# A change to a kernel

A Trainium2 kernel in raw Bass for eight cores. Each change is traced through the code before it is run; then its result is given, and at the end why.

## The inputs

From the reference program:

~~~python
kernel_name = 'mk_sandwich_d1_jaxref_1024_46088b'
def setup_inputs(seed: int = 0):
    np.random.seed(seed)
    _w = jnp.asarray
    def _L0_attn_setup():
        import jax, jax.numpy as jnp
        import numpy as np
        HIDDEN = 1024
        N_HEADS = 16
        HEAD_DIM = HIDDEN // N_HEADS
        WINDOW = 256
        HALF_W = WINDOW // 2
        GLOBAL_TOKENS = (0,)
        def _longformer_mask(seq_len: int) -> jnp.ndarray:
            idx = jnp.arange(seq_len)
            mask = jnp.abs(idx[:, None] - idx[None, :]) <= HALF_W
            for g in GLOBAL_TOKENS:
                if 0 <= g < seq_len:
                    mask = mask.at[g, :].set(True)
                    mask = mask.at[:, g].set(True)
            return mask
        key = jax.random.key(seed)
        ks = jax.random.split(key, 5)
        B, S = (1, 4096)
        scale = 0.02
        return {'x': jax.random.normal(ks[0], (B, S, HIDDEN), dtype=jnp.float32), 'Wq': jax.random.normal(ks[1], (HIDDEN, HIDDEN), dtype=jnp.float32) * scale, 'Wk': jax.random.normal(ks[2], (HIDDEN, HIDDEN), dtype=jnp.float32) * scale, 'Wv': jax.random.normal(ks[3], (HIDDEN, HIDDEN), dtype=jnp.float32) * scale, 'Wo': jax.random.normal(ks[4], (HIDDEN, HIDDEN), dtype=jnp.float32) * scale}
    _L0_attn_in = _L0_attn_setup()
    def _L0_ffn_setup():
        import jax, jax.numpy as jnp
        import numpy as np
        HIDDEN = 1024
        INNER = 4096
        def _weight_quant(w):
            scale = 1.0 / jnp.clip(jnp.mean(jnp.abs(w)), 1e-05)
            wq = jnp.clip(jnp.round(w * scale), -1.0, 1.0) / scale
            return w + jax.lax.stop_gradient(wq - w)
        def _act_quant(x):
            scale = 127.0 / jnp.clip(jnp.max(jnp.abs(x), axis=-1, keepdims=True), 1e-05)
            xq = jnp.clip(jnp.round(x * scale), -128.0, 127.0) / scale
            return x + jax.lax.stop_gradient(xq - x)
        def _bitlinear(x, w):
            return jnp.einsum('bsi,oi->bso', _act_quant(x), _weight_quant(w))
        key = jax.random.key(seed)
        k0, k1, k2, k3 = jax.random.split(key, 4)
        x = jax.random.normal(k0, (4, 2048, HIDDEN), dtype=jnp.float32)
        w_gate = jax.random.normal(k1, (INNER, HIDDEN), dtype=jnp.float32) / np.sqrt(HIDDEN)
        w_up = jax.random.normal(k2, (INNER, HIDDEN), dtype=jnp.float32) / np.sqrt(HIDDEN)
        w_down = jax.random.normal(k3, (HIDDEN, INNER), dtype=jnp.float32) / np.sqrt(INNER)
        return {'x': x, 'w_gate': w_gate, 'w_up': w_up, 'w_down': w_down}
    _L0_ffn_in = _L0_ffn_setup()
    _d = {
        "L0_attn_x": _L0_attn_in["x"],
        "L0_attn_Wq": _L0_attn_in["Wq"],
        "L0_attn_Wk": _L0_attn_in["Wk"],
        "L0_attn_Wv": _L0_attn_in["Wv"],
        "L0_attn_Wo": _L0_attn_in["Wo"],
        "L0_ffn_w_gate": _L0_ffn_in["w_gate"],
        "L0_ffn_w_up": _L0_ffn_in["w_up"],
        "L0_ffn_w_down": _L0_ffn_in["w_down"],
    }
    _x0 = _d["L0_attn_x"]
    _d["L0_attn_x"] = jax.random.normal(jax.random.fold_in(jax.random.key(seed), 1), (32, 2048, 1024), dtype=_x0.dtype)
    del _x0
    return _d
~~~

## The kernel

This version passes the check below. Parts that the changes do not touch are left out, as marked.

~~~python
import numpy as np
from contextlib import ExitStack
import concourse.bass as bass
import concourse.mybir as mybir
from concourse.bass_utils import run_bass_kernel_spmd
F32 = mybir.dt.float32
BF16 = mybir.dt.bfloat16
FP16 = mybir.dt.float16
FP8 = mybir.dt.float8e4
I32 = mybir.dt.int32
AF = mybir.ActivationFunctionType
ALU = mybir.AluOpType
AX = mybir.AxisListType
NCORES = 8
NSEQ = 4
S = 2048
NT = 16
NTILE = NSEQ * NT
H = 1024
HC = 8
NH = 16
INNER = 4096
IC = 32
ICB = 8
EPS = 1e-5
NW = 3
EXPOFF = -12.0
MAGIC = 1536.0
MAGIC23 = 12582912.0
FFN_DIMS = [(H, INNER), (H, INNER), (INNER, H)]
ATT = 5
FIRST = -5
LAST = NTILE + ATT + 1
VP = 132
VW = 8 * VP
def key_tiles(T):
    t = T % NT
    return [(c, T + c - 1) for c in range(3) if 0 <= t + c - 1 < NT]
def is_tile(i):
    return 0 <= i < NTILE
# ... lines 41 to 50 left out
                continue
            mi = terns[0][0] if terns else None
            if terns and mi in ready and p > ready[mi] and (k % 2 == 0 or not sums):
                jobs[p, u] = ("tern",) + terns.pop(0)
            elif sums:
                jobs[p, u] = ("abs",) + sums.pop(0)
                if jobs[p, u][2] == 31:
                    ready[jobs[p, u][1]] = p + 1
                    means[p + 1] = jobs[p, u][1]
            elif terns and mi in ready and p > ready[mi]:
                jobs[p, u] = ("tern",) + terns.pop(0)
            else:
                continue
            k += 1
    return jobs, means
class Plan:
    def __init__(self):
        self.fill = {}
        self.n = 0
        self.jobs, self.means = ffn_jobs()
        self.job_no = {key: k for k, key in enumerate(sorted(self.jobs))}
        self.job_at = sorted(self.jobs)
        self.terns = {}
        for key in self.job_at:
            if self.jobs[key][0] == "tern":
                self.terns[key] = len(self.terns)
        for p in range(FIRST, LAST + 1):
            for u in range(4):
                self.unit(p, u)
    def take(self, *key):
        self.fill[key] = self.n
        self.n += 1
    def unit(self, p, u):
        T = p - ATT
        if u == 0:
            if is_tile(T) and T % NT >= 2:
                self.take("s0", T)
        if u != 1 and is_tile(T) and T % NT == 1:
            self.take("vb", T // NT, max(u - 1, 0))
        if u == 1 and is_tile(T - 1):
            self.take("o", T - 1, 0)
            self.take("o", T - 1, 1)
        if u == 2 and is_tile(T):
            self.take("q0s", T)
        if u == 2 and is_tile(p + 4):
            self.take("x", p + 4, 0)
        if u == 3 and is_tile(T):
            self.take("q0a", T)
        if u == 3 and is_tile(p + 4):
            self.take("x", p + 4, 1)
        if is_tile(p):
            self.take("qk", p // 4, 4 * (p % 4) + u)
        if u < 2 and is_tile(p):
            self.take("v", p, u)
        if u >= 2 and is_tile(T - 1):
            self.take("wo", T - 1, u - 2)
        if u >= 2 and T == NTILE:
            self.take("wo", "first", u - 2)
        if u == 3 and p in self.means:
            self.take("mean", self.means[p])
class Kern:
    pass
def dma_slot(name, k, slots):
    return name + str((k - 1) % slots), 16 * ((k - 1) // slots + 1)
def k_col(i):
    return 512 * (i // 4 % 3) + 128 * (i % 4)
def q_col(i):
    return 512 * (i // 4 % 2) + 128 * (i % 4)
def bank(h, n):
    return h.work[n % NW]
def tensor_a(t_, h):
    sem, fill = h.sem, h.plan.fill
    seen = set()
    def take(n):
        if n >= NW:
            t_.wait_ge(sem["empty" + str(n % NW)], n // NW)
    def evicted(key):
        if key not in seen:
            seen.add(key)
            n = fill[key]
            t_.wait_ge(sem["empty" + str(n % NW)], n // NW + 1)
    def scores(T, u):
        U = 4 * T + u
        if U > 0:
            t_.wait_ge(sem["exped"], U)
        for c, i in key_tiles(T):
            for oc in range(8):
                evicted(("qk", i // 4, oc))
        for oc in range(8, 16):
            evicted(("qk", T // 4, oc))
        tiles = dict(key_tiles(T))
        order = [(2 * pr + e, c) for pr in range(2) for c in tiles for e in range(2)]
        for j, c in order:
            hc, p0 = (4 * u + j) // 2, 64 * (j % 2)
            kc = 1536 * hc + k_col(tiles[c])
            qc = 1024 * hc + q_col(T)
            o = 1024 * (j % 2) + 384 * (j // 2) + 128 * c
            mm = t_.matmul(h.S[:, o:o + 128],
                           h.KT[p0:p0 + 64, kc:kc + 128], h.QT[p0:p0 + 64, qc:qc + 128],
                           start=True, stop=True)
        mm.then_inc(sem["scored"], 1)
    def values(T, u):
        U = 4 * T + u
        glob = T % NT >= 2
        if U > 0:
            t_.wait_ge(sem["normed"], U)
        for _, i in key_tiles(T):
            evicted(("v", i, 0))
            evicted(("v", i, 1))
        if glob:
            for c in range(3):
                evicted(("vb", T // NT, c))
            evicted(("s0", T))
        t_.wait_ge(sem["masked"], U + 1)
        A = h.A[U % 2]
        tiles = key_tiles(T)
        for pr in range(2):
            for e in range(2):
                v0 = VP * (2 * u + pr) + 1 + 65 * e
                out = h.AV[:, 130 * pr + 65 * e:130 * pr + 65 * (e + 1)]
                if glob:
                    t_.matmul(out, h.A0[T % 2][:], h.V0bd[:, v0:v0 + 65], start=True, stop=False)
                for c, i in tiles:
                    a0 = 768 * e + 384 * pr + 128 * c
                    vi = VW * (i % 8) + v0
                    mm = t_.matmul(out, A[:, a0:a0 + 128], h.Vt[:, vi:vi + 65],
                                   start=(not glob and c == tiles[0][0]),
                                   stop=(c == tiles[-1][0]))
        mm.then_inc(sem["valued"], 1)
    def flip(key, src):
        n = fill[key]
        take(n)
        for j in range(4):
            mm = t_.matmul(bank(h, n)[:, 128 * j:128 * (j + 1)],
                           src[:, 128 * j:128 * (j + 1)], h.Ib[:], start=True, stop=True)
        mm.then_inc(sem["fill"], 1)
    def mini_scores(T):
        n = fill["q0s", T]
        t_.wait_ge(sem["q0bd"], T // NT + 1)
        take(n)
        for hc in range(HC):
            kc = 1536 * hc + k_col(T)
            mm = t_.matmul(bank(h, n)[:, 0:16], h.KT[:, kc:kc + 128],
                           h.Q0bd[:, 16 * hc:16 * (hc + 1)],
                           start=(hc == 0), stop=(hc == HC - 1))
        mm.then_inc(sem["fill"], 1)
    def mini_values(T):
        n = fill["q0a", T]
        evicted(("q0s", T))
        take(n)
        for hc in range(HC):
            o = VW * (T % 8) + VP * hc + 2
            t_.matmul(bank(h, n)[:, 2 * hc:2 * hc + 2], h.Vt[:, o:o + 128],
                      h.Aq0[:, 2 * hc:2 * hc + 2], start=True, stop=True)
        t_.matmul(bank(h, n)[:, 16:32], h.onesb[:], h.Aq0[:], start=True,
                  stop=True).then_inc(sem["fill"], 1)
    t_.wait_ge(sem["consts"], 1)
    for p in range(FIRST, LAST + 1):
        T = p - ATT
        for u in range(4):
            if is_tile(T):
                scores(T, u)
            if u == 0 and is_tile(T) and T % NT >= 2:
                n = fill["s0", T]
                t_.wait_ge(sem["k0bd"], T // NT + 1)
                take(n)
                for hc in range(HC):
                    qc = 1024 * hc + q_col(T)
                    mm = t_.matmul(bank(h, n)[:, 0:128], h.K0bd[:, 128 * hc:128 * (hc + 1)],
                                   h.QT[:, qc:qc + 128], start=(hc == 0),
                                   stop=(hc == HC - 1))
                mm.then_inc(sem["fill"], 1)
            if u != 1 and is_tile(T) and T % NT == 1:
                s, c = T // NT, max(u - 1, 0)
                evicted(("v", NT * s, 0))
                evicted(("v", NT * s, 1))
                n = fill["vb", s, c]
                w = min(512, VW - 512 * c)
                o = VW * (NT * s % 8) + 512 * c
                take(n)
                t_.matmul(bank(h, n)[:, 0:w], h.row0[:], h.Vt[:, o:o + w], start=True,
                          stop=True).then_inc(sem["fill"], 1)
            if u == 1 and is_tile(T - 1):
                t_.wait_ge(sem["normed"], 4 * T)
                for g in range(2):
                    flip(("o", T - 1, g), h.AO[:, 512 * g:512 * (g + 1)])
            if u == 2 and is_tile(T):
                mini_scores(T)
            if u == 3 and is_tile(T):
                mini_values(T)
            if u >= 2 and is_tile(p + 4):
                t_.wait_ge(sem["xhat"], p + 5)
                flip(("x", p + 4, u - 2), h.xh[(p + 4) % 2][:, 512 * (u - 2):512 * (u - 1)])
            if is_tile(p):
                m = p // 4
                for i in range(4 * m, 4 * m + 4):
                    evicted(("x", i, 0))
                    evicted(("x", i, 1))
                c = 4 * (p % 4) + u
                n = fill["qk", m, c]
                w, ld = (h.wkT, "wkld") if c < 8 else (h.wqT, "wqld")
                if m == 0:
                    t_.wait_ge(sem[ld + str(c % 8 // 4)], 16)
                take(n)
                for kc in range(HC):
                    mm = t_.matmul(bank(h, n)[:],
                                   w[:, H * kc + 128 * (c % 8):H * kc + 128 * (c % 8 + 1)],
                                   h.xhT[m % 2][:, 512 * kc:512 * (kc + 1)],
                                   start=(kc == 0), stop=(kc == HC - 1))
                mm.then_inc(sem["fill"], 1)
            if u > 0 and is_tile(T):
                values(T, u - 1)
            if u == 0 and is_tile(T - 1):
                values(T - 1, 3)
            if u < 2 and is_tile(p):
                n = fill["v", p, u]
                if p == 0:
                    t_.wait_ge(sem["wvld" + str(u)], 16)
                take(n)
                for kc in range(HC):
                    x0 = 512 * kc + 128 * (p % 4)
                    mm = t_.matmul(bank(h, n)[:], h.xhT[p // 4 % 2][:, x0:x0 + 128],
                                   h.wvT[:, H * kc + 512 * u:H * kc + 512 * (u + 1)],
                                   start=(kc == 0), stop=(kc == HC - 1))
                mm.then_inc(sem["fill"], 1)
            if u >= 2 and is_tile(T - 1):
                evicted(("o", T - 1, 0))
                evicted(("o", T - 1, 1))
                n = fill["wo", T - 1, u - 2]
                if T == 1:
                    t_.wait_ge(sem["wold" + str(u - 2)], 16)
                take(n)
                for hc in range(HC):
                    mm = t_.matmul(bank(h, n)[:], h.AOT[:, 128 * hc:128 * (hc + 1)],
                                   h.woT[:, H * hc + 512 * (u - 2):H * hc + 512 * (u - 1)],
                                   start=(hc == 0), stop=(hc == HC - 1))
                mm.then_inc(sem["fill"], 1)
            if u >= 2 and T == NTILE:
                n = fill["wo", "first", u - 2]
                t_.wait_ge(sem["ao0"], 2 * NSEQ)
                take(n)
                for hc in range(HC):
                    mm = t_.matmul(bank(h, n)[0:4, :], h.AO0T[:, 4 * hc:4 * (hc + 1)],
                                   h.woT[:, H * hc + 512 * (u - 2):H * hc + 512 * (u - 1)],
                                   start=(hc == 0), stop=(hc == HC - 1))
                mm.then_inc(sem["fill"], 1)
            if u == 3 and p in h.plan.means:
                mi = h.plan.means[p]
                n = fill["mean", mi]
                t_.wait_ge(sem["sabs"], mi + 1)
                take(n)
                t_.matmul(bank(h, n)[:, 0:1], h.onesf32[:], h.sabs1[mi][:], start=True,
                          stop=True).then_inc(sem["fill"], 1)
def vector_a(v, h):
    sem, fill = h.sem, h.plan.fill
    step = 0
    def then(instr):
        nonlocal step
        step += 1
        instr.then_inc(sem["v_step"], 1)
        v.wait_ge(sem["v_step"], step)
    def filled(key):
        n = fill[key]
        v.wait_ge(sem["fill"], n + 1)
        return bank(h, n), sem["empty" + str(n % NW)]
    def stats_x(j):
        q = h.statsA[j % 2]
        ld, val = dma_slot("xld", j + 1, 3)
        v.wait_ge(sem[ld], val)
        v.bn_stats(q[:, 0:6], h.xt[j % 3][:, 0:512])
        then(v.bn_stats(q[:, 6:12], h.xt[j % 3][:, 512:1024]))
        v.bn_aggr(q[:, 12:14], q[:, 0:12]).then_inc(sem["var1"], 1)
    def norm_x(j):
        q = h.statsA[j % 2]
        v.wait_ge(sem["rstd1"], j + 1)
        if j >= 2:
            v.wait_ge(sem["fill"], fill["x", j - 2, 1] + 1)
        v.tensor_scalar(h.xh[j % 2][:], h.xt[j % 3][:], q[:, 12:13], q[:, 15:16],
                        ALU.subtract, ALU.mult).then_inc(sem["xhat"], 1)
    def stats_o(k, key, rows, pj, q):
        for g in range(2):
            n = fill["wo", key, g]
            v.wait_ge(sem["empty" + str(n % NW)], n // NW + 1)
        v.bn_stats(q[0:rows, 0:6], pj[0:rows, 0:512])
        then(v.bn_stats(q[0:rows, 6:12], pj[0:rows, 512:1024]))
        v.bn_aggr(q[0:rows, 12:14], q[0:rows, 0:12]).then_inc(sem["var2"], 1)
    def norm_o(k, rows, pj, q):
        v.wait_ge(sem["rstd2"], k + 1)
        v.tensor_scalar(pj[0:rows, :], pj[0:rows, :], q[0:rows, 12:13], q[0:rows, 15:16],
                        ALU.subtract, ALU.mult).then_inc(sem["y"], 1)
    def mask(T, u):
        U = 4 * T + u
        a = h.A[U % 2].rearrange("p (h c k) -> p h c k", c=3, k=128)
        m = (h.mask1 if T % NT == 1 else h.mask).rearrange("p (c k) -> p c k", k=128)
        v.wait_ge(sem["exped"], U + 1)
        if T % NT == 0:
            a, m = a[:, :, 2:3, :], m[:, 1:2, :]
        elif T % NT == NT - 1:
            a, m = a[:, :, 0:1, :], m[:, 0:1, :]
        else:
            a = a[:, :, 0:3:2, :]
        v.tensor_tensor(a, a, m.unsqueeze(1).broadcast_to(list(a.shape)),
                        ALU.mult).then_inc(sem["masked"], 1)
    def norm_av(T, u):
        U = 4 * T + u
        v.wait_ge(sem["valued"], U + 1)
        av = h.AV[:, 0:260].rearrange("p (a b) -> p a b", b=130)
        rc = h.rec[U % 2].rearrange("p (a e) -> p a e", e=2)
        then(v.reciprocal(rc, av[:, :, 0:130:129]))
        v.tensor_tensor(
            h.AO[:, 256 * u:256 * (u + 1)].rearrange("p (a e d) -> p a e d", e=2, d=64),
            av[:, :, 1:129].rearrange("p a (e d) -> p a e d", d=64),
            rc.unsqueeze(3).broadcast_to([128, 2, 2, 64]), ALU.mult,
        ).then_inc(sem["normed"], 1)
    def first_rows(s):
        for e in range(2):
            n = fill["qk", 4 * s, 15]
            v.wait_ge(sem["empty" + str(n % NW)], n // NW + 1)
            if s > 0:
                v.wait_ge(sem["fill"], fill["q0s", NT * s - 1] + 1)
            r = slice(64 * e, 64 * (e + 1))
            q0 = q_col(NT * s)
            cp = v.tensor_copy(h.Q0bd[r, e:e + 127:18], h.QT[r, q0:q0 + 7 * 1024 + 1:1024])
        cp.then_inc(sem["q0bd"], 1)
    def first_keys(s):
        n = fill["qk", 4 * s, 7]
        v.wait_ge(sem["empty" + str(n % NW)], n // NW + 1)
        if s > 0:
            v.wait_ge(sem["fill"], fill["s0", NT * s - 1] + 1)
        for e in range(2):
            r = slice(64 * e, 64 * (e + 1))
            k0 = k_col(NT * s)
            cp = v.tensor_copy(h.K0bd[r, e:e + 911:130], h.KT[r, k0:k0 + 7 * 1536 + 1:1536])
        cp.then_inc(sem["k0bd"], 1)
    def first_values(s, c):
        w = min(512, VW - 512 * c)
        ps, empty = filled(("vb", s, c))
        if s > 0:
            v.wait_ge(sem["valued"], 4 * NT * s)
        v.tensor_tensor(h.V0bd[:, 512 * c:512 * c + w], ps[:, 0:w],
                        h.blocks[:, 512 * c:512 * c + w], ALU.mult).then_inc(empty, 1)
    def mini_sum(T):
        ps, empty = filled(("q0a", T))
        if T % NT == 0:
            v.tensor_copy(h.acc0[:], ps[:, 0:32]).then_inc(empty, 1)
        else:
            v.tensor_tensor(h.acc0[:], h.acc0[:], ps[:, 0:32], ALU.add).then_inc(empty, 1)
        n = fill["q0a", T]
        v.wait_ge(empty, n // NW + 1)
        if T % NT == NT - 1:
            s = T // NT
            then(v.reciprocal(h.acc0[:, 16:32], h.acc0[:, 16:32]))
            for e in range(2):
                r = slice(64 * e, 64 * (e + 1))
                v.tensor_tensor(h.AO0T[r, s:s + 29:4], h.acc0[r, e:16:2],
                                h.acc0[r, 16 + e:32:2], ALU.mult).then_inc(sem["ao0"], 1)
            v.wait_ge(sem["ao0"], 2 * (s + 1))
    v.wait_ge(sem["consts"], 1)
    for p in range(FIRST, LAST + 1):
        T = p - ATT
        for u in range(4):
            if u == 0:
                if is_tile(T - 2):
                    stats_o(T - 2, T - 2, 128, h.pj[T % 2], h.statsB[T % 2])
                if is_tile(p + 5):
                    stats_x(p + 5)
                if is_tile(T) and T % NT == 0:
                    first_rows(T // NT)
                if is_tile(T) and T % NT == 1:
                    first_keys(T // NT)
            if u != 1 and is_tile(T) and T % NT == 1:
                first_values(T // NT, max(u - 1, 0))
            if u == 1:
                if is_tile(T - 1):
                    for g in range(2):
                        ps, empty = filled(("o", T - 1, g))
                        v.tensor_copy(h.AOT[:, 512 * g:512 * (g + 1)],
                                      ps[:]).then_inc(empty, 1)
                if is_tile(T - 2):
                    norm_o(T - 2, 128, h.pj[T % 2], h.statsB[T % 2])
            if u >= 2 and is_tile(p + 4):
                j, g = p + 4, u - 2
                ps, empty = filled(("x", j, g))
                v.tensor_copy(
                    h.xhT[j // 4 % 2].rearrange("p (kc i c) -> p kc i c", i=4, c=128)[
                        :, 4 * g:4 * g + 4, j % 4, :],
                    ps.rearrange("p (j c) -> p j c", c=128)).then_inc(empty, 1)
            if u == 2 and is_tile(p + 5):
                norm_x(p + 5)
            if u == 3 and p in h.plan.means:
                mi = h.plan.means[p]
                v.wait_ge(sem["abs"], 32 * (mi + 1))
                v.reduce_sum(h.sabs1[mi][:], h.sabs[mi][:], AX.X).then_inc(sem["sabs"], 1)
            if is_tile(T):
                mask(T, u)
            if u == 3 and is_tile(T):
                mini_sum(T)
            if u > 0 and is_tile(T):
                norm_av(T, u - 1)
            if u == 0 and is_tile(T - 1):
                norm_av(T - 1, 3)
            if u < 2 and is_tile(p):
                ps, empty = filled(("v", p, u))
                o = VW * (p % 8) + VP * 4 * u
                v.tensor_copy(
                    h.Vt[:, o:o + 4 * VP].rearrange("p (a b) -> p a b", b=VP)[:, :, 2:130],
                    ps.rearrange("p (a b) -> p a b", b=128)).then_inc(empty, 1)
            if u == 3 and p in h.plan.means:
                mi = h.plan.means[p]
                ps, empty = filled(("mean", mi))
                v.tensor_scalar(h.dqb[mi][:], ps[:, 0:1], 1.0 / (INNER * H), 1e-5, ALU.mult,
                                ALU.max).then_inc(empty, 1)
                v.wait_ge(empty, fill["mean", mi] // NW + 1)
                v.reciprocal(h.wsb[mi][:], h.dqb[mi][:]).then_inc(sem["wscale"], 1)
        if T == NTILE + 1:
            stats_o(NTILE, "first", 4, h.pj0, h.statsA[0])
            norm_o(NTILE, 4, h.pj0, h.statsA[0])
    h.v_step_a = step
def scalar_a(s_, h):
    sem, fill = h.sem, h.plan.fill
    step = 0
    def rstd(q, rows, var, k, done):
        nonlocal step
        s_.wait_ge(sem[var], k + 1)
        step += 1
        s_.activation(q[0:rows, 14:15], q[0:rows, 13:14], AF.Ln,
                      bias=h.c_eps[0:rows, :]).then_inc(sem["s_step"], 1)
        s_.wait_ge(sem["s_step"], step)
        s_.activation(q[0:rows, 15:16], q[0:rows, 14:15], AF.Exp,
                      scale=-0.5).then_inc(sem[done], 1)
    def exps(T, u):
        U = 4 * T + u
        s_.wait_ge(sem["scored"], U + 1)
        a = h.A[U % 2].rearrange("p (e c) -> p e c", e=2)
        ps = h.S.rearrange("p (e c) -> p e c", e=2)[:, :, 0:768]
        if T % NT in (0, NT - 1):
            c = 128 if T % NT == 0 else 0
            a = a.rearrange("p e (h c) -> p e h c", h=2)[:, :, :, c:c + 256]
            ps = ps.rearrange("p e (h c) -> p e h c", h=2)[:, :, :, c:c + 256]
        s_.activation(a, ps, AF.Exp, bias=h.cm12[:]).then_inc(sem["exped"], 1)
    def evict_o(key, k, g, rows, pj):
        n = fill["wo", key, g]
        s_.wait_ge(sem["fill"], n + 1)
        if k >= 2:
            s_.wait_ge(sem["x1"], k - 1)
        s_.activation(pj[0:rows, 512 * g:512 * (g + 1)], bank(h, n)[0:rows, :], AF.Identity,
                      bias=h.czero[0:rows, :]).then_inc(sem["empty" + str(n % NW)], 1)
    s_.wait_ge(sem["consts"], 1)
    for p in range(FIRST, LAST + 1):
        T = p - ATT
        for u in range(4):
            if is_tile(T):
                exps(T, u)
            if u == 0 and is_tile(T) and T % NT >= 2:
                n = fill["s0", T]
                s_.wait_ge(sem["fill"], n + 1)
                s_.activation(h.A0[T % 2][:], bank(h, n)[:, 0:128], AF.Exp,
                              bias=h.cm12[:]).then_inc(sem["empty" + str(n % NW)], 1)
            if u == 2 and is_tile(T):
                n = fill["q0s", T]
                s_.wait_ge(sem["fill"], n + 1)
                s_.activation(h.Aq0[:], bank(h, n)[:, 0:16], AF.Exp,
                              bias=h.cm12[:]).then_inc(sem["empty" + str(n % NW)], 1)
            if u == 0 and is_tile(T - 2):
                rstd(h.statsB[T % 2], 128, "var2", T - 2, "rstd2")
            if u == 1 and is_tile(p + 5):
                rstd(h.statsA[(p + 5) % 2], 128, "var1", p + 5, "rstd1")
            if is_tile(p):
# ... lines 519 to 521 left out
                if c < 8:
                    o = 1536 * c + 512 * (m % 3)
                    s_.activation(h.KT[:, o:o + 512], bank(h, n)[:], AF.Identity,
                                  bias=h.czero[:]).then_inc(sem["empty" + str(n % NW)], 1)
                else:
                    o = 1024 * (c - 8) + 512 * (m % 2)
                    s_.activation(h.QT[:, o:o + 512], bank(h, n)[:], AF.Identity, scale=0.125,
                                  bias=h.czero[:]).then_inc(sem["empty" + str(n % NW)], 1)
            if (p, u) in h.plan.jobs:
                kind, mi, ti = h.plan.jobs[p, u]
# ... lines 532 to 538 left out
                else:
                    r = h.plan.terns[p, u]
                    s_.wait_ge(sem["rounded"], r + 1)
                    if r >= 2:
                        st, val = dma_slot("wtst", r - 1, 2)
                        s_.wait_ge(sem[st], val)
                    s_.activation(h.wt8[r % 2][:], w[:], AF.Sign, bias=h.cmagic[:],
                                  saturate=False).then_inc(sem["tern"], 1)
            if u >= 2 and is_tile(T - 1):
                evict_o(T - 1, T - 1, u - 2, 128, h.pj[(T - 1) % 2])
# ... lines 549 to 553 left out
def sync_a(q, h):
    sem, plan = h.sem, h.plan
    n_abs = n_tern = 0
    def load_x(j):
        if j >= 3:
            q.wait_ge(sem["xhat"], j - 2)
        ld, _ = dma_slot("xld", j + 1, 3)
        q.dma_start(out=h.xt[j % 3][:],
                    in_=h.xflat[128 * j:128 * (j + 1), :]).then_inc(sem[ld], 16)
    def load_w(k):
        kind, mi, ti = plan.jobs[plan.job_at[k]]
        rows, _ = FFN_DIMS[mi]
        r, cc = ti % (rows // 128), ti // (rows // 128)
        ld, _ = dma_slot("wld", k + 1, 3)
        q.dma_start(out=h.wld[k % 3][:],
                    in_=(h.wg, h.wu, h.wd)[mi][128 * r:128 * (r + 1),
                                               1024 * cc:1024 * (cc + 1)],
                    ).then_inc(sem[ld], 16)
    load_x(0)
    load_x(1)
    for p in range(FIRST, LAST + 1):
        T = p - ATT
# ... lines 576 to 620 left out
def gpsimd_a(g, h):
    sem, plan = h.sem, h.plan
    step = 0
    def done(instr):
        nonlocal step
        step += 1
        instr.then_inc(sem["g_step"], 1)
        g.wait_ge(sem["g_step"], step)
    for w, src, ld in ((h.wkT, h.wk, "wkld"), (h.wvT, h.wv, "wvld"), (h.wqT, h.wq, "wqld"),
                       (h.woT, h.wo, "wold")):
        for hf in range(2):
            g.dma_start(
                out=w.rearrange("p (kc o) -> p kc o", o=H)[:, :, 512 * hf:512 * (hf + 1)],
                in_=src[:, 512 * hf:512 * (hf + 1)].rearrange("(kc p) o -> p kc o", p=128),
            ).then_inc(sem[ld + str(hf)], 16)
    for buf, val in ((h.Ib, 1.0), (h.I16, 1.0)):
# ... lines 637 to 639 left out
    for buf, val in ((h.onesf32, 1.0), (h.onesb, 1.0), (h.b1536, MAGIC), (h.cm12, EXPOFF),
                     (h.cm1536, -MAGIC), (h.c_eps, EPS), (h.czero, 0.0), (h.cmagic, -MAGIC23),
                     (h.K0bd, 0.0), (h.Q0bd, 0.0), (h.Vt, 1.0), (h.row0, 0.0),
                     (h.mask, 1.0), (h.blocks, 1.0)):
# ... lines 644 to 656 left out
    for p in range(FIRST, LAST + 1):
        T = p - ATT
# ... lines 659 to 682 left out
NBLK = NTILE * ICB
LAG_T = 9
LAG_D = 10
def flip_order():
    order = [("x", 0, 0), ("x", 0, 1)]
    for b in range(NBLK + LAG_T):
        t, icb = b // ICB, b % ICB
        if icb in (5, 6) and t + 1 < NTILE:
            order += [("x", t + 1, icb - 5)]
        if b >= LAG_T:
            order += [("h", b - LAG_T)]
    return {key: u for u, key in enumerate(order)}
def attention_done(e, h):
    sem, plan = h.sem, h.plan
    e.wait_ge(sem["fill"], plan.n)
    for b in range(NW):
        e.wait_ge(sem["empty" + str(b)], (plan.n - b + NW - 1) // NW)
    e.wait_ge(sem["normed"], 4 * NTILE)
    e.wait_ge(sem["x1"], NTILE + 1)
    for slot in range(2):
        e.wait_ge(sem["x1st" + str(slot)], 16 * (NTILE // 2 + (1 if slot == 0 else 0)))
    for slot in range(2):
        e.wait_ge(sem["wtst" + str(slot)], 16 * 48)
def tensor_b(t_, h):
    sem, ps = h.sem, h.psum
    use = flip_order()
    attention_done(t_, h)
    def flip(key, src):
        u = use[key]
        if u >= 2:
            t_.wait_ge(sem["flip_e"], u - 1)
        for j in range(4):
            mm = t_.matmul(ps["PB"][:, 512 * (u % 2) + 128 * j:512 * (u % 2) + 128 * (j + 1)],
                           src[:, 128 * j:128 * (j + 1)], h.I16[:], start=True, stop=True)
        mm.then_inc(sem["flip_f"], 1)
    def flip_x(t, grp):
        t_.wait_ge(sem["uact"], 2 * t + grp + 1)
        flip(("x", t, grp), h.uact[t % 2][:, 512 * grp:512 * (grp + 1)])
    flip_x(0, 0)
    flip_x(0, 1)
    for b in range(NBLK + LAG_D):
        t, icb = b // ICB, b % ICB
        if b < NBLK:
            if icb == 0:
                t_.wait_ge(sem["flip_e"], use["x", t, 1] + 1)
            if t == 0:
                t_.wait_ge(sem["wguld" + str(icb)], 32)
            if b >= 2:
                t_.wait_ge(sem["silu"], b - 1)
            for kc in range(HC):
                mm = t_.matmul(h.gate_ps[b % 2], h.xqT[t % 2][:, 128 * kc:128 * (kc + 1)],
                               h.wg_sb[:, INNER * kc + 512 * icb:INNER * kc + 512 * (icb + 1)],
                               start=(kc == 0), stop=(kc == HC - 1))
            mm.then_inc(sem["gate_f"], 1)
            if icb in (5, 6) and t + 1 < NTILE:
                flip_x(t + 1, icb - 5)
            if b >= 2:
                t_.wait_ge(sem["hprod"], b - 1)
            for kc in range(HC):
                mm = t_.matmul(h.up_ps[b % 2], h.xqT[t % 2][:, 128 * kc:128 * (kc + 1)],
                               h.wu_sb[:, INNER * kc + 512 * icb:INNER * kc + 512 * (icb + 1)],
                               start=(kc == 0), stop=(kc == HC - 1))
            mm.then_inc(sem["up_f"], 1)
        if LAG_T <= b < NBLK + LAG_T:
            c = b - LAG_T
            ct, ck = c // ICB, c % ICB
            t_.wait_ge(sem["uh"], 4 * ct + ck // 2 + 1)
            flip(("h", c), h.uh[ct % 2][:, 512 * ck:512 * (ck + 1)])
        if b >= LAG_D:
            c = b - LAG_D
            ct, ck = c // ICB, c % ICB
            t_.wait_ge(sem["flip_e"], use["h", c] + 1)
            if ck == 0 and ct > 0:
                t_.wait_ge(sem["down_e"], ct)
            if ct == 0:
                t_.wait_ge(sem["wdld" + str(ck)], 16)
            for j in range(4):
                ic = 4 * ck + j
                for hf in range(2):
                    mm = t_.matmul(
                        ps["PA"][:, 512 * hf:512 * (hf + 1)],
                        h.hqT[c % 4][:, 128 * j:128 * (j + 1)],
                        h.wd_sb[:, H * ic + 512 * hf:H * ic + 512 * (hf + 1)],
                        start=(ic == 0), stop=(ic == IC - 1))
            if ck == ICB - 1:
                mm.then_inc(sem["down_f"], 1)
def vector_b(v, h):
    sem, ps = h.sem, h.psum
    attention_done(v, h)
    step = h.v_step_a
    def then(instr):
        nonlocal step
        step += 1
        instr.then_inc(sem["v_step"], 1)
        v.wait_ge(sem["v_step"], step)
    def rsqrt(q, a, y):
        v.tensor_scalar(q[:, y + 1:y + 2], q[:, a:a + 1], EPS, -0.5, ALU.add, ALU.mult)
        then(v.tensor_scalar(q[:, y + 2:y + 3], q[:, a:a + 1], EPS, None, ALU.add))
        then(v.tensor_scalar(q[:, y + 3:y + 4].bitcast(I32), q[:, y + 2:y + 3].bitcast(I32),
                             1, None, ALU.logical_shift_right))
        then(v.tensor_scalar(q[:, y:y + 1].bitcast(I32), q[:, y + 3:y + 4].bitcast(I32),
                             -1.0, 1597463007.0, ALU.mult, ALU.add))
        for it in range(3):
            then(v.tensor_scalar(q[:, y + 4:y + 5], q[:, y:y + 1], q[:, y:y + 1],
                                 q[:, y + 1:y + 2], ALU.mult, ALU.mult))
            then(v.tensor_scalar(q[:, y:y + 1], q[:, y + 4:y + 5], 1.5, q[:, y:y + 1],
                                 ALU.add, ALU.mult))
# ... lines 790 to 818 left out
    def scales_h(t):
        q = h.statsC[t % 4]
        v.wait_ge(sem["hmax"], ICB * (t + 1))
        then(v.tensor_reduce(q[:, 21:22], h.hpart[t % 2][:], AX.X, ALU.max))
        then(v.tensor_scalar(q[:, 21:22], q[:, 21:22], 1e-5, None, ALU.max))
        then(v.reciprocal(q[:, 22:23], q[:, 21:22]))
        v.tensor_scalar(q[:, 20:21], q[:, 21:22], 1.0 / 127.0, h.dqb[2][:], ALU.mult,
                        ALU.mult)
        v.tensor_scalar(q[:, 19:20], q[:, 22:23], 127.0, None,
                        ALU.mult).then_inc(sem["hscale"], 1)
    def out_norm(t):
        q = h.statsC[t % 4]
# ... lines 831 to 844 left out
    for t in range(NTILE):
        q = h.statsC[t % 4]
        for icb in range(ICB):
            b = ICB * t + icb
            c = slice(512 * icb, 512 * (icb + 1))
            v.wait_ge(sem["silu"], b + 1)
            v.wait_ge(sem["up_f"], b + 1)
            if t >= 2 and icb == 0:
                v.wait_ge(sem["uh"], 4 * (t - 1))
            v.scalar_tensor_tensor(h.Hb[t % 2][:, c], h.gs_sb[b % 2][:], q[:, 18:19],
                                   h.up_ps[b % 2], ALU.mult,
                                   ALU.mult).then_inc(sem["hprod"], 1)
            v.wait_ge(sem["hprod"], b + 1)
            v.tensor_reduce(h.hpart[t % 2][:, icb:icb + 1], h.Hb[t % 2][:, c], AX.X,
                            ALU.max, apply_absolute_value=True).then_inc(sem["hmax"], 1)
            if icb == 1 and t + 1 < NTILE:
                stats(t + 1)
            if icb == 2 and t + 1 < NTILE:
                quant(t + 1)
            if icb == 4 and t >= 2:
                out_norm(t - 2)
        scales_h(t)
    out_norm(NTILE - 2)
    out_norm(NTILE - 1)
def scalar_b(s_, h):
    sem, ps = h.sem, h.psum
    use = flip_order()
    attention_done(s_, h)
    def evict_x(t, grp):
        u = use["x", t, grp]
        s_.wait_ge(sem["flip_f"], u + 1)
        s_.activation(h.xqT[t % 2][:, 512 * grp:512 * (grp + 1)],
                      ps["PB"][:, 512 * (u % 2):512 * (u % 2) + 512], AF.Identity,
                      bias=h.cm1536[:]).then_inc(sem["flip_e"], 1)
    def round_h(t, part):
        if part == 0:
            s_.wait_ge(sem["hscale"], t + 1)
        c = slice(1024 * part, 1024 * (part + 1))
        s_.activation(h.uh[t % 2][:, c], h.Hb[t % 2][:, c], AF.Identity,
                      scale=h.statsC[t % 4][:, 19:20],
                      bias=h.b1536[:]).then_inc(sem["uh"], 1)
    evict_x(0, 0)
    evict_x(0, 1)
    for b in range(NBLK + LAG_D + 1):
        t, icb = b // ICB, b % ICB
        if b > LAG_D and (b - LAG_D) % ICB == 0:
            dt = (b - LAG_D) // ICB - 1
            s_.wait_ge(sem["down_f"], dt + 1)
            if dt >= 2:
                s_.wait_ge(sem["out"], dt - 1)
            s_.activation(h.d_sb[dt % 2][:], ps["PA"][:], AF.Identity,
                          scale=h.statsC[dt % 4][:, 20:21],
                          bias=h.czero[:]).then_inc(sem["down_e"], 1)
        if b < NBLK:
            s_.wait_ge(sem["gate_f"], b + 1)
            if icb == 0:
                s_.wait_ge(sem["uact"], 2 * (t + 1))
            if b >= 2:
                s_.wait_ge(sem["hprod"], b - 1)
            s_.activation(h.gs_sb[b % 2][:], h.gate_ps[b % 2], AF.Silu,
                          scale=h.statsC[t % 4][:, 17:18],
                          bias=h.czero[:]).then_inc(sem["silu"], 1)
        if icb < 2 and 0 < t <= NTILE:
            round_h(t - 1, 2 * icb)
            round_h(t - 1, 2 * icb + 1)
        if icb in (5, 6) and t + 1 < NTILE:
            evict_x(t + 1, icb - 5)
        if LAG_T <= b < NBLK + LAG_T:
            c = b - LAG_T
            u = use["h", c]
            s_.wait_ge(sem["flip_f"], u + 1)
            s_.activation(h.hqT[c % 4][:], ps["PB"][:, 512 * (u % 2):512 * (u % 2) + 512],
                          AF.Identity, bias=h.cm1536[:]).then_inc(sem["flip_e"], 1)
def sync_b(q, h):
    sem = h.sem
    attention_done(q, h)
    def load_x1(t):
        if t >= 6:
            q.wait_ge(sem["out"], t - 5)
        ld, _ = dma_slot("x1ld", t + 1, 6)
        q.dma_start(out=h.x1t[t % 6][:],
                    in_=h.x1d[128 * t:128 * (t + 1), :]).then_inc(sem[ld], 16)
    load_x1(0)
    for icb in range(ICB):
        for dst, src in ((h.wg_sb, h.wgTd), (h.wu_sb, h.wuTd)):
            q.dma_start(
                out=dst.rearrange("p (kc i) -> p kc i", i=INNER)[
                    :, :, 512 * icb:512 * (icb + 1)],
                in_=src[:, 512 * icb:512 * (icb + 1)].rearrange("(kc p) n -> p kc n", p=128),
            ).then_inc(sem["wguld" + str(icb)], 16)
        if icb == 0:
            load_x1(1)
    for ck in range(ICB):
        q.dma_start(
            out=h.wd_sb[:, 4 * H * ck:4 * H * (ck + 1)].rearrange("p (ic o) -> p ic o", o=H),
            in_=h.wdTd[512 * ck:512 * (ck + 1), :].rearrange("(ic p) o -> p ic o", p=128),
        ).then_inc(sem["wdld" + str(ck)], 16)
    for t in range(2, 5):
        load_x1(t)
    for to in range(NTILE):
        if to + 5 < NTILE:
            load_x1(to + 5)
        q.wait_ge(sem["out"], to + 1)
        so, _ = dma_slot("outst", to + 1, 2)
        q.dma_start(out=h.yflat[128 * to:128 * (to + 1), :],
                    in_=h.out_sb[to % 2][:]).then_inc(sem[so], 16)
    for slot in range(2):
        q.wait_ge(sem["outst" + str(slot)], 16 * NTILE // 2)
SEMS = (["consts", "g_step", "v_step", "s_step", "scored", "exped", "masked",
         "valued", "normed", "fill", "k0bd", "q0bd", "ao0", "var1", "rstd1", "xhat",
         "var2", "rstd2", "y", "x1", "xr0ld", "abs", "sabs", "wscale", "rounded", "tern",
         "flip_f", "flip_e", "gate_f", "silu", "up_f", "hprod", "hmax", "hscale", "uh",
         "uact", "down_f", "down_e", "out"]
        + [n + str(i) for n, k in (("empty", NW), ("wkld", 2), ("wvld", 2), ("wqld", 2),
                                   ("wold", 2), ("wld", 3), ("xld", 3), ("xrld", 2),
                                   ("x1st", 2), ("wtst", 2), ("x1ld", 6), ("wguld", 8),
                                   ("wdld", 8), ("outst", 2))
           for i in range(k)])
def build():
    nc = bass.Bass("TRN2", target_bir_lowering=False)
    h = Kern()
    h.plan = Plan()
    h.x = nc.dram_tensor("x", [NSEQ, S, H], F32, kind="ExternalInput").ap()
    h.xflat = h.x.rearrange("s t h -> (s t) h")
    h.wq = nc.dram_tensor("wq", [H, H], F32, kind="ExternalInput").ap()
    h.wk = nc.dram_tensor("wk", [H, H], F32, kind="ExternalInput").ap()
    h.wv = nc.dram_tensor("wv", [H, H], F32, kind="ExternalInput").ap()
    h.wo = nc.dram_tensor("wo", [H, H], F32, kind="ExternalInput").ap()
    h.wg = nc.dram_tensor("wg", [H, INNER], F32, kind="ExternalInput").ap()
    h.wu = nc.dram_tensor("wu", [H, INNER], F32, kind="ExternalInput").ap()
    h.wd = nc.dram_tensor("wd", [INNER, H], F32, kind="ExternalInput").ap()
    h.y = nc.dram_tensor("y", [NSEQ, S, H], F32, kind="ExternalOutput").ap()
    h.yflat = h.y.rearrange("s t h -> (s t) h")
    h.x1d = nc.dram_tensor("x1d", [NSEQ * S, H], BF16, kind="Internal").ap()
    h.wgTd = nc.dram_tensor("wgTd", [H, INNER], FP8, kind="Internal").ap()
    h.wuTd = nc.dram_tensor("wuTd", [H, INNER], FP8, kind="Internal").ap()
    h.wdTd = nc.dram_tensor("wdTd", [INNER, H], FP8, kind="Internal").ap()
    with ExitStack() as es:
        def sb(name, shape, dt):
            return es.enter_context(nc.sbuf_tensor(name, shape, dt))
        h.Ib = sb("Ib", [128, 128], BF16)
        h.I16 = sb("I16", [128, 128], FP16)
        h.onesf32 = sb("onesf32", [128, 128], F32)
        h.onesb = sb("onesb", [128, 128], BF16)
        h.b1536 = sb("b1536", [128, 1], F32)
        h.cm12 = sb("cm12", [128, 1], F32)
        h.cm1536 = sb("cm1536", [128, 1], F32)
        h.cmagic = sb("cmagic", [128, 1], F32)
        h.c_eps = sb("c_eps", [128, 1], F32)
        h.czero = sb("czero", [128, 1], F32)
        h.wsb = [sb(f"wsb{i}", [128, 1], F32) for i in range(3)]
        h.dqb = [sb(f"dqb{i}", [128, 1], F32) for i in range(3)]
        h.sem = {n: es.enter_context(nc.semaphore(n)) for n in SEMS}
        with ExitStack() as ea:
            def sa(name, shape, dt):
                return ea.enter_context(nc.sbuf_tensor(name, shape, dt))
            h.S = ea.enter_context(nc.psum_tensor("S", [128, 2048], F32))
            h.AV = ea.enter_context(nc.psum_tensor("AV", [128, 512], F32))
            h.work = [ea.enter_context(nc.psum_tensor(f"W{i}", [128, 512], F32))
# ... lines 1004 to 1007 left out
            h.row0 = sa("row0", [128, 128], BF16)
            h.wqT = sa("wqT", [128, HC * H], BF16)
            h.wkT = sa("wkT", [128, HC * H], BF16)
            h.wvT = sa("wvT", [128, HC * H], BF16)
            h.woT = sa("woT", [128, HC * H], BF16)
            h.KT = sa("KT", [128, HC * 1536], BF16)
            h.QT = sa("QT", [128, HC * 1024], BF16)
            h.Vt = sa("Vt", [128, 8 * VW], BF16)
            h.xhT = [sa(f"xhT{i}", [128, HC * 512], BF16) for i in range(2)]
            h.xt = [sa(f"xt{i}", [128, 1024], F32) for i in range(3)]
            h.xh = [sa(f"xh{i}", [128, 1024], BF16) for i in range(2)]
            h.A = [sa(f"A{i}", [128, 1536], BF16) for i in range(2)]
            h.A0 = [sa(f"A0{i}", [128, 128], BF16) for i in range(2)]
            h.Aq0 = sa("Aq0", [128, 16], BF16)
            h.K0bd = sa("K0bd", [128, HC * 128], BF16)
            h.Q0bd = sa("Q0bd", [128, HC * 16], BF16)
            h.V0bd = sa("V0bd", [128, VW], BF16)
            h.acc0 = sa("acc0", [128, 32], F32)
            h.AO0T = sa("AO0T", [128, HC * 4], BF16)
            h.rec = [sa(f"rec{i}", [128, 4], F32) for i in range(2)]
            h.AO = sa("AO", [128, 1024], BF16)
            h.AOT = sa("AOT", [128, 1024], BF16)
            h.pj = [sa(f"pj{i}", [128, 1024], BF16) for i in range(2)]
            h.xr = [sa(f"xr{i}", [128, 1024], F32) for i in range(2)]
# ... lines 1032 to 1041 left out
                def _(t):
                    tensor_a(t, h)
                @block.vector
                def _(v):
                    vector_a(v, h)
                @block.scalar
                def _(s_):
                    scalar_a(s_, h)
                @block.sync
                def _(q):
                    sync_a(q, h)
                @block.gpsimd
                def _(g):
                    gpsimd_a(g, h)
        with ExitStack() as eb:
            def sc(name, shape, dt):
                return eb.enter_context(nc.sbuf_tensor(name, shape, dt))
            h.psum = {}
            for p, w in (("PA", 1024), ("PB", 1024), ("PC", 512), ("PD", 512), ("PE", 512),
                         ("PF", 512)):
                h.psum[p] = eb.enter_context(nc.psum_tensor(p, [128, w], F32))
            h.gate_ps = [h.psum["PC"][:], h.psum["PD"][:]]
            h.up_ps = [h.psum["PE"][:], h.psum["PF"][:]]
            h.wg_sb = sc("wg_sb", [128, HC * INNER], FP8)
            h.wu_sb = sc("wu_sb", [128, HC * INNER], FP8)
            h.wd_sb = sc("wd_sb", [128, IC * H], FP8)
            h.Hb = [sc(f"Hb{i}", [128, INNER], BF16) for i in range(2)]
            h.xqT = [sc(f"xqT{i}", [128, 1024], BF16) for i in range(2)]
            h.x1t = [sc(f"x1t{i}", [128, 1024], BF16) for i in range(6)]
            h.uact = [sc(f"uact{i}", [128, 1024], FP16) for i in range(2)]
            h.uh = [sc(f"uh{i}", [128, INNER], FP16) for i in range(2)]
            h.hqT = [sc(f"hqT{i}", [128, 512], BF16) for i in range(4)]
            h.gs_sb = [sc(f"gs_sb{i}", [128, 512], BF16) for i in range(2)]
# ... lines 1075 to 1080 left out
                def _(t):
                    tensor_b(t, h)
                @block.vector
                def _(v):
                    vector_b(v, h)
                @block.scalar
                def _(s_):
                    scalar_b(s_, h)
                @block.sync
                def _(q):
                    sync_b(q, h)
    return nc
_PROGRAM_CACHE = {}
def _get_program():
    if "nc" not in _PROGRAM_CACHE:
        _PROGRAM_CACHE["nc"] = build()
    return _PROGRAM_CACHE["nc"]
# ... lines 1098 to 1118 left out
~~~

## The check

Each version is built for the chip and then run in the instruction-level simulator with its race detector on. The run must end, and the outputs must be finite and agree with the reference within bounds. A version can fail by a data race, a semaphore race, a deadlock, NaN or inf, wrong values, a read of memory that it has not written, or a refusal by the build. The simulator fills memory that was never written with NaN and refuses most reads of bytes that still belong to an earlier tile. The race detector takes semaphore waits and drains, with what follows from them, as order. Queue order serves between TensorE's matmuls and transposes, except in the row-tile case below; on another engine it does not order a compute instruction's write after an earlier compute instruction's read, whatever the distance. It also counts as data races, when nothing orders them, two engines on one PSUM bank and 32-partition quadrant, reads included; two matmuls from different row tiles of one tiling mode into one bank and quadrant; and two Pool instructions in which different Q7 cores both read or both write the same 16 partitions, the cores being counted from each operand's start partition. A wait on an engine's compute instruction covers its earlier compute instructions. Most reads of SBUF or PSUM bytes last written under another tensor's name are refused, padding included.

## Change 1, to the kernel above

~~~diff
--- before.py
+++ after.py
@@ -727,12 +727,11 @@
                 t_.wait_ge(sem["flip_e"], use["x", t, 1] + 1)
             if t == 0:
                 t_.wait_ge(sem["wguld" + str(icb)], 32)
-            if b >= 2:
-                t_.wait_ge(sem["silu"], b - 1)
+            t_.wait_ge(sem["gz"], b + 1)
             for kc in range(HC):
                 mm = t_.matmul(h.gate_ps[b % 2], h.xqT[t % 2][:, 128 * kc:128 * (kc + 1)],
                                h.wg_sb[:, INNER * kc + 512 * icb:INNER * kc + 512 * (icb + 1)],
-                               start=(kc == 0), stop=(kc == HC - 1))
+                               start=False, stop=(kc == HC - 1))
             mm.then_inc(sem["gate_f"], 1)
             if icb in (5, 6) and t + 1 < NTILE:
                 flip_x(t + 1, icb - 5)
@@ -883,6 +882,9 @@
         s_.activation(h.uh[t % 2][:, c], h.Hb[t % 2][:, c], AF.Identity,
                       scale=h.statsC[t % 4][:, 19:20],
                       bias=h.b1536[:]).then_inc(sem["uh"], 1)
+    for z in range(2):
+        s_.activation(h.gate_ps[z], h.gate_ps[z], AF.Identity, scale=0.0,
+                      bias=h.czero[:]).then_inc(sem["gz"], 1)
     evict_x(0, 0)
     evict_x(0, 1)
     for b in range(NBLK + LAG_D + 1):
@@ -904,6 +906,10 @@
             s_.activation(h.gs_sb[b % 2][:], h.gate_ps[b % 2], AF.Silu,
                           scale=h.statsC[t % 4][:, 17:18],
                           bias=h.czero[:]).then_inc(sem["silu"], 1)
+            if b + 2 < NBLK:
+                s_.wait_ge(sem["silu"], b + 1)
+                s_.activation(h.gate_ps[b % 2], h.gate_ps[b % 2], AF.Identity, scale=0.0,
+                              bias=h.czero[:]).then_inc(sem["gz"], 1)
         if icb < 2 and 0 < t <= NTILE:
             round_h(t - 1, 2 * icb)
             round_h(t - 1, 2 * icb + 1)
@@ -953,7 +959,7 @@
 SEMS = (["consts", "g_step", "v_step", "s_step", "scored", "exped", "masked",
          "valued", "normed", "fill", "k0bd", "q0bd", "ao0", "var1", "rstd1", "xhat",
          "var2", "rstd2", "y", "x1", "xr0ld", "abs", "sabs", "wscale", "rounded", "tern",
-         "flip_f", "flip_e", "gate_f", "silu", "up_f", "hprod", "hmax", "hscale", "uh",
+         "flip_f", "flip_e", "gz", "gate_f", "silu", "up_f", "hprod", "hmax", "hscale", "uh",
          "uact", "down_f", "down_e", "out"]
         + [n + str(i) for n, k in (("empty", NW), ("wkld", 2), ("wvld", 2), ("wqld", 2),
                                    ("wold", 2), ("wld", 3), ("xld", 3), ("xrld", 2),
~~~

### Trace

**Step 1. The hunks.**
- Hunk 1, `tensor_b`: for every `b` the wait `silu >= b - 1` (used when `b >= 2`) becomes `gz >= b + 1`. All eight gate matmuls now take `start=False`. Touched: `h.gate_ps[b % 2]`, which is PC or PD, 512 fp32 columns each (one 2 KiB bank).
- Hunk 2, `scalar_b`, before `evict_x(0, 0)`: two activations, each with `h.gate_ps[z]` as both output and input, `scale=0.0`, bias `h.czero`, each raising `gz`.
- Hunk 3, `scalar_b`, after the Silu of block `b`: when `b + 2 < NBLK`, a wait on `silu >= b + 1`, then the same in-place activation on `gate_ps[b % 2]`, raising `gz`.
- Hunk 4: the name `gz` joins `SEMS`.

**Step 2. Counts of `gz`.** `NBLK` is 64 * 8 = 512. The prologue gives `gz = 2`. Trip `b` of ScalarE adds one for `b = 0..509`, so after trip `b` the value is `b + 3`, and the last value is 512.
- TensorE at `b = 0` needs 1 and at `b = 1` needs 2; both come from the prologue.
- At `b = 2` it needs 3, which comes after Silu 0. At `b = 100` it needs 101, after Silu 98. At `b = 511` it needs 512, after Silu 509.

Every count is met exactly, and one engine alone increments `gz`, so no foreign increment can satisfy a wait.

**Step 3. Can the new wait make a cycle?** The old code waited for Silu `b - 2` before gate `b`. The new one waits for the zeroing that follows that Silu on the same engine. That zeroing waits only on `silu >= b - 1`, raised by the Silu just ahead of it. The Silu waits on `gate_f`, `uact` at `icb == 0`, and `hprod`, as before. `hprod` of block `b - 2` comes from VectorE after `up_f`, and the up matmul of that block precedes gate `b` in TensorE order. No new backward edge appears.

**Step 4. Is the in-loop zeroing ordered against its neighbours?** Silu `b` reads `gate_ps[b % 2]`; `s_.wait_ge(sem["silu"], b + 1)` waits for its completion before the zeroing writes the bank. Gate `b + 2` waits for `gz >= b + 3`, so the zeroing is complete before TensorE writes there. Meanwhile TensorE may be running gate `b + 1`, which is in the other bank. VectorE reads `gs_sb` and `up_ps` (PE, PF), not PC or PD, in the printed lines; parts of `vector_b` are left out. No conflict is visible here.

**Step 5. Does `start=False` add the right thing from the second use on?** The Trainium skill's PSUM page states that ScalarE writes neither set nor clear `has_written`, and that zero is the one seed safe whichever way the bit stands. After gates 0 and 1 cover all 512 columns on 128 partitions, the bits are set. Gate 2 adds onto what ScalarE wrote. With a finite input, `0.0 * x + 0` is zero, so by the page's bit rules the eight products add up to the right sum. An fp32 PSUM operand for input and output is legal for ScalarE. If the prologue left zeros, gates 0 and 1 would by the same bit rules be right too: a clear bit gives overwrite on the first product and addition after it, and a set bit gives addition onto zero.

**Step 6. What does the prologue read?** The instruction is `s_.activation(h.gate_ps[z], h.gate_ps[z], AF.Identity, scale=0.0, ...)`. It is not a memset: the input operand is the bank itself. So the question is who wrote PC and PD, under those names, before it.

`h.psum[p]` is allocated in the second `ExitStack`, after the attention tensors are released. The printed writers of PC and PD are the gate matmuls and these activations. Gate 0 waits for `gz >= 1` and gate 1 for `gz >= 2`, both of which come only after the prologue read. Hence no printed write precedes it.

**Step 7. Whose bytes are they then?** Attention uses S (2048 fp32 columns, four banks), AV (one bank) and W0, W1, W2 (three banks), eight in all. The second phase uses PA and PB (two banks each) and PC, PD, PE, PF, again eight. Allocated in printed order, PC takes AV's bank and PD takes W0's. Whatever the placement, all eight banks belonged to attention tensors, so PC and PD hold bytes last written under S, AV or W names, or never written.

With that placement AV is written only in columns 0 to 259: `130 * pr + 65 * e` reaches at most 195, plus 65 is 260. Columns 260 to 511 of that bank are never written and hold NaN.

**Step 8. Does a zero scale make the read harmless?** The activation computes `func(scale * in + bias)`, so the input is still fetched. The check refuses most reads of bytes last written under another tensor's name, and columns 0 to 259 of AV are such bytes. Had the read been let through, `0.0 * NaN` would still be NaN in columns 260 to 511.

**Step 9. Could a wait or an earlier write close it?** `attention_done(s_, h)` orders the read after the end of attention, so there is no race, but it writes nothing. The left-out part of `vector_b` cannot serve as an ordered writer for this read: after `attention_done` the prologue activations have no wait of their own. The remaining left-out lines of `build` are not guessed at.

**Step 10. Weighing.** Counts and order in the steady loop hold. The prologue reads PC and PD ahead of any write under those names, on every schedule, as the first ScalarE instruction of the second phase. NaN in PC would follow only if that read were permitted. The forecast is a refused read of memory still holding another tensor's data.

Verdict before the run: it reads memory that it has not written, or goes out of bounds (chance of passing: 4 in 100).

### Result

The version read memory that it had not written, or went out of bounds.

~~~text
RuntimeError: Attempt to read data for psum tensor PC (id: 8) accessed memory that's potentially conflicting with
  - AV (line 1008, 
~~~

## Why change 1 failed

Another version passed the same check. Against the failing version (the hunks that bear on the fault; 7 others are left out):

~~~diff
--- before.py
+++ after.py
@@ -727,11 +726,12 @@
                 t_.wait_ge(sem["flip_e"], use["x", t, 1] + 1)
             if t == 0:
                 t_.wait_ge(sem["wguld" + str(icb)], 32)
-            t_.wait_ge(sem["gz"], b + 1)
+            if b >= 2:
+                t_.wait_ge(sem["silu"], b - 1)
             for kc in range(HC):
                 mm = t_.matmul(h.gate_ps[b % 2], h.xqT[t % 2][:, 128 * kc:128 * (kc + 1)],
                                h.wg_sb[:, INNER * kc + 512 * icb:INNER * kc + 512 * (icb + 1)],
-                               start=False, stop=(kc == HC - 1))
+                               start=(kc == 0), stop=(kc == HC - 1))
             mm.then_inc(sem["gate_f"], 1)
             if icb in (5, 6) and t + 1 < NTILE:
                 flip_x(t + 1, icb - 5)
@@ -882,9 +882,6 @@
         s_.activation(h.uh[t % 2][:, c], h.Hb[t % 2][:, c], AF.Identity,
                       scale=h.statsC[t % 4][:, 19:20],
                       bias=h.b1536[:]).then_inc(sem["uh"], 1)
-    for z in range(2):
-        s_.activation(h.gate_ps[z], h.gate_ps[z], AF.Identity, scale=0.0,
-                      bias=h.czero[:]).then_inc(sem["gz"], 1)
     evict_x(0, 0)
     evict_x(0, 1)
     for b in range(NBLK + LAG_D + 1):
@@ -906,10 +903,6 @@
             s_.activation(h.gs_sb[b % 2][:], h.gate_ps[b % 2], AF.Silu,
                           scale=h.statsC[t % 4][:, 17:18],
                           bias=h.czero[:]).then_inc(sem["silu"], 1)
-            if b + 2 < NBLK:
-                s_.wait_ge(sem["silu"], b + 1)
-                s_.activation(h.gate_ps[b % 2], h.gate_ps[b % 2], AF.Identity, scale=0.0,
-                              bias=h.czero[:]).then_inc(sem["gz"], 1)
         if icb < 2 and 0 < t <= NTILE:
             round_h(t - 1, 2 * icb)
             round_h(t - 1, 2 * icb + 1)
~~~

The message reports a read of PSUM tensor `PC` while its bytes still belonged to `AV`. The cause is the prologue in `scalar_b`: `s_.activation(h.gate_ps[z], h.gate_ps[z], AF.Identity, scale=0.0, ...)` takes the bank as its input. For `z = 0` that is `PC`. The first gate matmul into `PC` waits for `gz >= 1`, which this same activation raises, so nothing printed writes `PC` first.

In the printed order `S` takes banks 0 to 3 and `AV` bank 4. `PA` and `PB` again take 0 to 3, so `PC` is bank 4. The deciding rule, from the check and the message, is that most reads of bytes last written under another name are refused. Here, on an fp32 operand, a scale of 0.0 does not remove the fetch.

The repair deletes the prologue and in-loop activations and restores `start=(kc == 0)` with the `silu` wait, so the gate matmul overwrites first. This is a cure.

For a chip the printed lines show no wrong sum. Finite leftovers times 0.0 give zero. The PSUM page says data persists between kernels, so columns 260 to 511 of `AV`'s bank, which no printed line writes before the prologue, hold whatever was left there. A NaN or inf there would stay in the seed but not reach the sum: the last `start=True` matmul into `AV` cleared the written-bits of the whole bank, no later matmul set them in those columns, and so the first product of gate 0 overwrites there. Not run.

The trace in hindsight. The forecast was right. Steps 6 to 8 decided it: the zeroing has the bank as input, no printed writer precedes it, and the bytes belonged to `AV`. Recounted: `gz` is `b + 3` after trip `b`, 512 after `b = 509`; `AV` is written in columns 0 to 259; `PC` lands on bank 4. The message settles that `PC` overlaps `AV` and that the read is refused. It does not settle the NaN of step 8 or the steady loop of steps 2 to 5; the passing version has neither zeroing, so those stay not run. Step 9 touched left-out lines of `vector_b`, but its argument needs only that the prologue has no wait after `attention_done`.

To carry over. When a PSUM bank is cleared by an activation with scale 0.0 on an fp32 operand instead of a memset, treat it as a read of that bank, and check that some instruction wrote it under the same tensor name beforehand, above all where a second allocation phase reuses the banks.
